# Group 1's q rotation moved from the Vector engine to ScalarE and GpSimd, with the convolution-weight split and spread rescheduled around it

A Trainium2 kernel in raw Bass, reviewed for correctness before it was run.

## The reference

~~~python
import numpy as np
import jax
import jax.numpy as jnp
def _softmax(x, axis=-1):
    return jax.nn.softmax(x, axis=axis)
def _gelu(x):
    return jax.nn.gelu(x, approximate=True)
def _silu(x):
    return jax.nn.silu(x)
def _sigmoid(x):
    return jax.nn.sigmoid(x)
def _layernorm(x, axis=-1, eps=1e-05):
    m = jnp.mean(x, axis=axis, keepdims=True)
    v = jnp.var(x, axis=axis, keepdims=True)
    return (x - m) / jnp.sqrt(v + eps)
def _scatter_add(tgt, idx, src, axis=0):
    return tgt.at[idx].add(src)
def _segment_sum(src, seg, n):
    return jax.ops.segment_sum(src, seg, n)
kernel_name = 'mk_adaln_attn_ffn_d1_seqx_r8_e07daf'
def setup_inputs(seed: int=0):
    np.random.seed(seed)
    _w = jnp.asarray
    def _rec_inputs():
        import jax
        import jax.numpy as jnp
        _rk = jax.random.key(seed)
        x = -1.394e-06 + 0.9999 * jax.random.normal(jax.random.fold_in(_rk, 1), (32, 32, 256), jnp.float32)
        _lenS = 32 - jax.random.randint(jax.random.fold_in(_rk, 7), (32,), 0, max(1, 32 // 4) + 1, jnp.int32)
        _lenS2 = 32 - jax.random.randint(jax.random.fold_in(_rk, 8), (32,), 0, max(1, 32 // 4) + 1, jnp.int32)
        cond_2048 = -0.00499425 + 1.0058 * jax.random.normal(jax.random.fold_in(_rk, 11), (32, 256), jnp.float32)
        return (x, cond_2048)
    x, cond_2048 = _rec_inputs()
    def _L0_cond_setup():
        import jax, jax.numpy as jnp
        import numpy as np
        B, T, D = (16, 128, 256)
        key = jax.random.key(seed)
        k0, k1, k2, k3 = jax.random.split(key, 4)
        scale = 1.0 / np.sqrt(D)
        return {'initial_state': jax.random.normal(k0, (B, D), jnp.float32), 'inputs': jax.random.normal(k1, (B, T, D), jnp.float32), 'W_ih': jax.random.normal(k2, (D, 3 * D), jnp.float32) * scale, 'W_hh': jax.random.normal(k3, (D, 3 * D), jnp.float32) * scale, 'b_ih': jnp.zeros((3 * D,), jnp.float32), 'b_hh': jnp.zeros((3 * D,), jnp.float32)}
    _L0_cond_all = _L0_cond_setup()
    _L0_cond_in = {k: v for k, v in _L0_cond_all.items() if k in ('W_ih', 'W_hh', 'b_ih', 'b_hh')}
    del _L0_cond_all
    def _L0_attn_setup():
        import jax, jax.numpy as jnp
        import numpy as np
        import math
        HIDDEN = 256
        NUM_HEADS = 32
        HEAD_DIM = 64
        WINDOW = 128
        GLOBAL_HEADS = 2
        LOCAL_HEADS = NUM_HEADS - GLOBAL_HEADS
        ROPE_BASE = 10000.0
        def rotate_half(x):
            x1, x2 = jnp.split(x, 2, axis=-1)
            return jnp.concatenate([-x2, x1], axis=-1)
        def rope_cos_sin(positions, dim):
            inv_freq = 1.0 / ROPE_BASE ** (jnp.arange(0, dim, 2, dtype=jnp.float32) / dim)
            freqs = positions[:, None].astype(jnp.float32) * inv_freq[None, :]
            emb = jnp.concatenate([freqs, freqs], axis=-1)
            return (jnp.cos(emb)[None, None], jnp.sin(emb)[None, None])
        def apply_rope(q, k, q_pos, k_pos):
            cos_q, sin_q = rope_cos_sin(q_pos, q.shape[-1])
            cos_k, sin_k = rope_cos_sin(k_pos, k.shape[-1])
            return (q * cos_q + rotate_half(q) * sin_q, k * cos_k + rotate_half(k) * sin_k)
        def sliding_window_attention_blockwise(q, k, v, window_size):
            B, H, L, D = q.shape
            block = min(window_size, 128)
            scale = 1.0 / math.sqrt(D)
            outs = []
            for start in range(0, L, block):
                end = min(start + block, L)
                ks = max(0, start - window_size // 2)
                ke = end
                qb = q[:, :, start:end]
                kb = k[:, :, ks:ke]
                vb = v[:, :, ks:ke]
                s = jnp.einsum('bhqd,bhkd->bhqk', qb, kb) * scale
                qi = jnp.arange(start, end)[:, None]
                ki = jnp.arange(ks, ke)[None, :]
                s = jnp.where(qi >= ki, s, -jnp.inf)
                a = jax.nn.softmax(s, axis=-1)
                outs.append(jnp.einsum('bhqk,bhkd->bhqd', a, vb))
            return jnp.concatenate(outs, axis=2)
        def global_attention(q, k, v):
            B, H, L, D = q.shape
            scale = 1.0 / math.sqrt(D)
            s = jnp.einsum('bhqd,bhkd->bhqk', q, k) * scale
            causal = jnp.tril(jnp.ones((L, L), dtype=bool))
            s = jnp.where(causal[None, None], s, -jnp.inf)
            a = jax.nn.softmax(s, axis=-1)
            return jnp.einsum('bhqk,bhkd->bhqd', a, v)
        key = jax.random.key(seed)
        k1, k2, k3, k4, k5, k6 = jax.random.split(key, 6)
        B, L = (2, 512)
        P = NUM_HEADS * HEAD_DIM
        return {'hidden_states': jax.random.normal(k1, (B, L, HIDDEN), dtype=jnp.float32), 'Wq': jax.random.normal(k2, (P, HIDDEN), dtype=jnp.float32) * 0.02, 'Wk': jax.random.normal(k3, (P, HIDDEN), dtype=jnp.float32) * 0.02, 'Wv': jax.random.normal(k4, (P, HIDDEN), dtype=jnp.float32) * 0.02, 'Wo': jax.random.normal(k5, (HIDDEN, P), dtype=jnp.float32) * 0.02, 'bo': jax.random.normal(k6, (HIDDEN,), dtype=jnp.float32) * 0.02}
    _L0_attn_all = _L0_attn_setup()
    _L0_attn_in = {k: v for k, v in _L0_attn_all.items() if k in ('Wq', 'Wk', 'Wv', 'Wo', 'bo')}
    del _L0_attn_all
    def _L0_cond2_setup():
        import jax, jax.numpy as jnp
        import numpy as np
        key = jax.random.key(seed)
        k1, k2, k3 = jax.random.split(key, 3)
        B, L, D, K = (4, 512, 256, 4)
        x = jax.random.normal(k1, (B, L, D), dtype=jnp.float32)
        w = jax.random.normal(k2, (K, 1, D), dtype=jnp.float32) * 0.1
        b = jax.random.normal(k3, (D,), dtype=jnp.float32) * 0.1
        return {'x': x, 'w': w, 'b': b}
    _L0_cond2_all = _L0_cond2_setup()
    _L0_cond2_in = {k: v for k, v in _L0_cond2_all.items() if k in ('b',)}
    del _L0_cond2_all
    def _L0_ffn_setup():
        import jax, jax.numpy as jnp
        import numpy as np
        N_EXPERTS = 8
        TOP_K = 2
        D_MODEL = 256
        D_FF = 128
        BATCH, SEQ = (2, 256)
        def _trunc_normal(key, shape, fan_in):
            std = jnp.sqrt(1.0 / 3.0) / jnp.sqrt(float(fan_in))
            return jax.random.truncated_normal(key, -2.0, 2.0, shape, dtype=jnp.float32) * std
        key = jax.random.key(seed)
        kx, kr, k1, k2, k3 = jax.random.split(key, 5)
        x = jax.random.normal(kx, (BATCH, SEQ, D_MODEL), dtype=jnp.float32)
        router_w = jax.random.uniform(kr, (N_EXPERTS, D_MODEL), dtype=jnp.float32, minval=-1.0, maxval=1.0) / jnp.sqrt(float(D_MODEL))
        w1 = _trunc_normal(k1, (N_EXPERTS, D_MODEL, D_FF), D_MODEL)
        w2 = _trunc_normal(k2, (N_EXPERTS, D_MODEL, D_FF), D_MODEL)
        w3 = _trunc_normal(k3, (N_EXPERTS, D_FF, D_MODEL), D_FF)
        return {'x': x, 'router_w': router_w, 'w1': w1, 'w2': w2, 'w3': w3}
    _L0_ffn_all = _L0_ffn_setup()
    _L0_ffn_in = {k: v for k, v in _L0_ffn_all.items() if k in ('router_w', 'w1', 'w2', 'w3')}
    del _L0_ffn_all
    return {'x': x, 'cond_2048': cond_2048, 'L0_cond_W_ih': _L0_cond_in['W_ih'], 'L0_cond_W_hh': _L0_cond_in['W_hh'], 'L0_cond_b_ih': _L0_cond_in['b_ih'], 'L0_cond_b_hh': _L0_cond_in['b_hh'], 'L0_attn_Wq': _L0_attn_in['Wq'], 'L0_attn_Wk': _L0_attn_in['Wk'], 'L0_attn_Wv': _L0_attn_in['Wv'], 'L0_attn_Wo': _L0_attn_in['Wo'], 'L0_attn_bo': _L0_attn_in['bo'], 'L0_cond2_b': _L0_cond2_in['b'], 'L0_ffn_router_w': _L0_ffn_in['router_w'], 'L0_ffn_w1': _L0_ffn_in['w1'], 'L0_ffn_w2': _L0_ffn_in['w2'], 'L0_ffn_w3': _L0_ffn_in['w3']}
def reference(x, cond_2048, L0_cond_W_ih, L0_cond_W_hh, L0_cond_b_ih, L0_cond_b_hh, L0_attn_Wq, L0_attn_Wk, L0_attn_Wv, L0_attn_Wo, L0_attn_bo, L0_cond2_b, L0_ffn_router_w, L0_ffn_w1, L0_ffn_w2, L0_ffn_w3):
    import jax
    import jax.numpy as jnp
    def _L0_cond_ref(initial_state, inputs, W_ih, W_hh, b_ih, b_hh):
        import jax, jax.numpy as jnp
        import numpy as np
        B, T, D = (16, 128, 256)
        def cell(h, x):
            gi = x @ W_ih + b_ih
            gh = h @ W_hh + b_hh
            i_r, i_z, i_n = jnp.split(gi, 3, axis=-1)
            h_r, h_z, h_n = jnp.split(gh, 3, axis=-1)
            r = jax.nn.sigmoid(i_r + h_r)
            z = jax.nn.sigmoid(i_z + h_z)
            n = jnp.tanh(i_n + r * h_n)
            h_new = (1.0 - z) * n + z * h
            return (h_new, h_new)
        xs = jnp.swapaxes(inputs, 0, 1)
        _, hs = jax.lax.scan(cell, initial_state, xs)
        return jnp.swapaxes(hs, 0, 1)
    def _L0_attn_ref(hidden_states, Wq, Wk, Wv, Wo, bo):
        import jax, jax.numpy as jnp
        import numpy as np
        import math
        HIDDEN = 256
        NUM_HEADS = 32
        HEAD_DIM = 64
        WINDOW = 128
        GLOBAL_HEADS = 2
        LOCAL_HEADS = NUM_HEADS - GLOBAL_HEADS
        ROPE_BASE = 10000.0
        def rotate_half(x):
            x1, x2 = jnp.split(x, 2, axis=-1)
            return jnp.concatenate([-x2, x1], axis=-1)
        def rope_cos_sin(positions, dim):
            inv_freq = 1.0 / ROPE_BASE ** (jnp.arange(0, dim, 2, dtype=jnp.float32) / dim)
            freqs = positions[:, None].astype(jnp.float32) * inv_freq[None, :]
            emb = jnp.concatenate([freqs, freqs], axis=-1)
            return (jnp.cos(emb)[None, None], jnp.sin(emb)[None, None])
        def apply_rope(q, k, q_pos, k_pos):
            cos_q, sin_q = rope_cos_sin(q_pos, q.shape[-1])
            cos_k, sin_k = rope_cos_sin(k_pos, k.shape[-1])
            return (q * cos_q + rotate_half(q) * sin_q, k * cos_k + rotate_half(k) * sin_k)
        def sliding_window_attention_blockwise(q, k, v, window_size):
            B, H, L, D = q.shape
            block = min(window_size, 128)
            scale = 1.0 / math.sqrt(D)
            outs = []
            for start in range(0, L, block):
                end = min(start + block, L)
                ks = max(0, start - window_size // 2)
                ke = end
                qb = q[:, :, start:end]
                kb = k[:, :, ks:ke]
                vb = v[:, :, ks:ke]
                s = jnp.einsum('bhqd,bhkd->bhqk', qb, kb) * scale
                qi = jnp.arange(start, end)[:, None]
                ki = jnp.arange(ks, ke)[None, :]
                s = jnp.where(qi >= ki, s, -jnp.inf)
                a = jax.nn.softmax(s, axis=-1)
                outs.append(jnp.einsum('bhqk,bhkd->bhqd', a, vb))
            return jnp.concatenate(outs, axis=2)
        def global_attention(q, k, v):
            B, H, L, D = q.shape
            scale = 1.0 / math.sqrt(D)
            s = jnp.einsum('bhqd,bhkd->bhqk', q, k) * scale
            causal = jnp.tril(jnp.ones((L, L), dtype=bool))
            s = jnp.where(causal[None, None], s, -jnp.inf)
            a = jax.nn.softmax(s, axis=-1)
            return jnp.einsum('bhqk,bhkd->bhqd', a, v)
        B, L, _ = hidden_states.shape
        q = jnp.einsum('blh,ph->blp', hidden_states, Wq).reshape(B, L, NUM_HEADS, HEAD_DIM).transpose(0, 2, 1, 3)
        k = jnp.einsum('blh,ph->blp', hidden_states, Wk).reshape(B, L, NUM_HEADS, HEAD_DIM).transpose(0, 2, 1, 3)
        v = jnp.einsum('blh,ph->blp', hidden_states, Wv).reshape(B, L, NUM_HEADS, HEAD_DIM).transpose(0, 2, 1, 3)
        pos = jnp.arange(L)
        q, k = apply_rope(q, k, pos, pos)
        ql, qg = (q[:, :LOCAL_HEADS], q[:, LOCAL_HEADS:])
        kl, kg = (k[:, :LOCAL_HEADS], k[:, LOCAL_HEADS:])
        vl, vg = (v[:, :LOCAL_HEADS], v[:, LOCAL_HEADS:])
        out_local = sliding_window_attention_blockwise(ql, kl, vl, WINDOW)
        out_global = global_attention(qg, kg, vg)
        out = jnp.concatenate([out_local, out_global], axis=1)
        out = out.transpose(0, 2, 1, 3).reshape(B, L, NUM_HEADS * HEAD_DIM)
        return jnp.einsum('blp,hp->blh', out, Wo) + bo
    def _L0_cond2_ref(x, w, b):
        import jax, jax.numpy as jnp
        import numpy as np
        K = w.shape[0]
        D = x.shape[-1]
        y = jax.lax.conv_general_dilated(x, w, window_strides=(1,), padding=[(K - 1, 0)], feature_group_count=D, dimension_numbers=('NWC', 'WIO', 'NWC'))
        return y + b
    def _L0_ffn_ref(x, router_w, w1, w2, w3):
        import jax, jax.numpy as jnp
        import numpy as np
        N_EXPERTS = 8
        TOP_K = 2
        D_MODEL = 256
        D_FF = 128
        BATCH, SEQ = (2, 256)
        def _trunc_normal(key, shape, fan_in):
            std = jnp.sqrt(1.0 / 3.0) / jnp.sqrt(float(fan_in))
            return jax.random.truncated_normal(key, -2.0, 2.0, shape, dtype=jnp.float32) * std
        B, S, D = x.shape
        xf = x.reshape(-1, D)
        n_tokens = xf.shape[0]
        logits = xf @ router_w.T
        topk_vals, topk_idx = jax.lax.top_k(logits, TOP_K)
        topk_weights = jax.nn.softmax(topk_vals, axis=-1)
        gate = jax.nn.silu(jnp.einsum('nd,edf->enf', xf, w1))
        value = jnp.einsum('nd,edf->enf', xf, w2)
        expert_out = jnp.einsum('enf,efd->end', gate * value, w3)
        tok = jnp.arange(n_tokens)[:, None]
        selected = expert_out[topk_idx, tok]
        out = jnp.sum(selected * topk_weights[..., None], axis=1)
        return out.reshape(B, S, D)
    x = x + _L0_attn_ref(_L0_cond_ref(cond_2048, x, L0_cond_W_ih, L0_cond_W_hh, L0_cond_b_ih, L0_cond_b_hh), L0_attn_Wq, L0_attn_Wk, L0_attn_Wv, L0_attn_Wo, L0_attn_bo)
    x = x + _L0_ffn_ref(_L0_cond2_ref(x, cond_2048[:, None, :], L0_cond2_b), L0_ffn_router_w, L0_ffn_w1, L0_ffn_w2, L0_ffn_w3)
    return x
_drawn_inputs = setup_inputs
def setup_inputs(seed=0):
    import zlib
    import numpy as np
    out = dict(_drawn_inputs(seed))
    spreads = {'L0_cond_b_ih': (0.0, 0.1), 'L0_cond_b_hh': (0.0, 0.1)}
    factors = {'L0_attn_Wq': 3.404, 'L0_attn_Wk': 3.506}
    for name, (base, spread) in spreads.items():
        noise = np.random.default_rng([zlib.crc32(name.encode()), seed]).standard_normal(out[name].shape)
        drawn = base * np.exp(spread * noise) if base else spread * noise
        out[name] = jnp.asarray(drawn.astype(out[name].dtype))
    for name, factor in factors.items():
        out[name] = (out[name] * factor).astype(out[name].dtype)
    return out
~~~

## The kernel before

This version passed the check below.

Parts that the change does not touch are left out, as marked.

~~~python
from contextlib import ExitStack
import concourse.bass as bass
from concourse import mybir
F32 = mybir.dt.float32
F16 = mybir.dt.float16
U32 = mybir.dt.uint32
ALU = mybir.AluOpType
ACT = mybir.ActivationFunctionType
AX = mybir.AxisListType
P = 128
BATCH, STEPS, DIM = 32, 32, 256
TOKENS = BATCH * STEPS
KC = DIM // P
HEADS, HEAD_DIM = 32, 64
HALF = HEAD_DIM // 2
PER_GROUP = P // HALF
GROUPS = HEADS // PER_GROUP
CB = 4
CW = DIM // CB
TILE_B = P // STEPS
TILES = TOKENS // P
BH = BATCH // 2
TH = TOKENS // 2
TILES_H = TILES // 2
HP = PER_GROUP // 2
VW = PER_GROUP * HEAD_DIM
EXPERTS, FF = 8, 128
CH_GROUPS = DIM // CB
QUARTERS = 4
QB = BATCH // QUARTERS
QT = TOKENS // QUARTERS
QTILES = QT // P
HALF_FIRST = ((0, 0), (0, 1), (1, 0), (1, 1))
CHUNK_FIRST = ((0, 0), (1, 0), (0, 1), (1, 1))
SPLIT = 256.0
QK_COLS = KC * 2 * DIM
V_COLS = KC * VW
WO_COLS = HP * DIM
W1_COLS = EXPERTS * KC * FF
W3_COLS = EXPERTS * DIM
RW_COLS = KC * EXPERTS
QK_AT = 0
QK1_AT = QK_AT + QK_COLS
V_AT = QK1_AT + QK_COLS
WO_AT = V_AT + V_COLS
RW_AT = WO_AT + WO_COLS
# ... lines 47 to 49 left out
USED_COLS = W3_AT + W3_COLS
A_LOOPS = STEPS // 2
A_HALF = A_LOOPS // 2
A_SPLIT, A_SPLIT_2, A_SPLIT_END = 3, 9, A_LOOPS - 2
SPLITS = A_SPLIT_END - A_SPLIT
SPLIT_STEP = -(-USED_COLS // SPLITS)
SPLIT_COLS = SPLIT_STEP * SPLITS
CHUNK = STEPS // A_HALF
X_FIRST = 2 * A_SPLIT + 2
WARM = 24
KEEP = 11
KEEP_C = 5
ROT = 6
TAB_MASK = ROT * STEPS
TAB_IDENT = TAB_MASK + STEPS
TAB_IOTA = TAB_IDENT + P
TAB_COLS = TAB_IOTA + EXPERTS
def block_kernel(nc: bass.Bass, x_t, h0, w_ih, w_hh, gate_bias, w_first, w_qk, w_v, w_o, bo, tables, w_conv, conv_b, out):
    ctx = ExitStack()
    with ctx:
        def sb(name, shape, dt=F32):
            return ctx.enter_context(nc.sbuf_tensor(name, shape, dt))
        def pb(name, shape):
            return ctx.enter_context(nc.psum_tensor(name, shape, F32))
        def sem(name):
            return ctx.enter_context(nc.semaphore(name))
# ... lines 76 to 107 left out
        soft = sb("soft", [P, 2, TILES_H * PER_GROUP, STEPS])
        prob = sb("prob", [P, 2, TILES_H * PER_GROUP, STEPS])
        stats = sb("stats", [P, 2, 3, TILES_H * PER_GROUP])
        p_bd = sb("p_bd", [P, 2, TILES_H * PER_GROUP, P])
        o_hi = sb("o_hi", [P, HP, TOKENS], F16)
        o_lo = sb("o_lo", [P, HP, TOKENS], F16)
        qk_cols = 2 * TOKENS
        q_s = arena[:, 0:qk_cols].rearrange("p (a b t) -> p a b t", a=2, b=BATCH)
        k_s = arena[:, qk_cols:2 * qk_cols].rearrange("p (a b t) -> p a b t", a=2, b=BATCH)
        prods = arena[:, 2 * qk_cols:4 * qk_cols].rearrange("p (u n c) -> p u n c", u=2, n=2)
        conv_raw = w_gru[:, :, :, :, :].rearrange("p a k c g -> p (a k c g)")[:, 0:CH_GROUPS * STEPS]\
            .rearrange("p (g t) -> p g t", g=CH_GROUPS)
        conv_w = xT[:, :, :, :].rearrange("p k t b -> p (k t b)")[:, 0:CH_GROUPS * STEPS].bitcast(F16)\
            .rearrange("p (g t n) -> p g t n", g=CH_GROUPS, n=2)
        conv_bd = k_bd[:, :, :, :, :].rearrange("p a b h t -> p (a b h t)").bitcast(F16)\
            .rearrange("p (g c t n) -> p g c t n", g=CH_GROUPS, c=CB, n=2)
        x_turned_f = arena[:, 0:qk_cols].rearrange("p (m b c) -> p m b c", m=KC, b=BATCH)
        y_turned_f = arena[:, qk_cols:2 * qk_cols].rearrange("p (m b t) -> p m b t", m=KC, b=BATCH)
        out_f = arena[:, 2 * qk_cols:3 * qk_cols].rearrange("p (n c) -> p n c", n=TILES)
        at = 3 * qk_cols
        gate_f = arena[:, at:at + 2 * QT].rearrange("p (u c) -> p u c", u=2)
        hid_f = arena[:, at + 2 * QT:at + 4 * QT].rearrange("p (u c) -> p u c", u=2)
        xc_hi = hs_hi[:, :, :, :].rearrange("p m a b -> p m (a b)")
        xc_lo = hs_lo[:, :, :, :].rearrange("p m a b -> p m (a b)")
        y_hi, y_lo = o_hi, o_lo
# ... lines 133 to 143 left out
        iota = tab[:, TAB_IOTA:TAB_IOTA + EXPERTS]
        def qk_w(w, at, pair, k):
            a = at + (k * 2 + pair) * DIM
            return w[:, a:a + DIM]
        def v_w(w, k):
            return w[:, V_AT + k * VW:V_AT + (k + 1) * VW]
        def over(table, n):
            return table.rearrange("p (o t) -> p o t", o=1).broadcast_to([P, n, STEPS])
        gru_loaded = sem("gru_loaded")
# ... lines 153 to 189 left out
        v_ready = sem("v_ready")
        scored = sem("scored")
        masked = sem("masked")
        max_ready = sem("max_ready")
# ... lines 194 to 196 left out
        rsum_ready = sem("rsum_ready")
        prob_ready = sem("prob_ready")
        prob_turned = sem("prob_turned")
        attended = sem("attended")
        o_headed = sem("o_headed")
        o_split = sem("o_split")
        o_projected = sem("o_projected")
        conv_loaded = sem("conv_loaded")
        conv_w_headed = sem("conv_w_headed")
        conv_w_split = sem("conv_w_split")
        conv_bd_dve = sem("conv_bd_dve")
        conv_bd_act = sem("conv_bd_act")
        conv_bd_pool = sem("conv_bd_pool")
        x_turned = sem("x_turned")
        x_headed = sem("x_headed")
        x_split = sem("x_split")
        convolved = sem("convolved")
        y_turned = sem("y_turned")
        y_headed = sem("y_headed")
        y_split = sem("y_split")
        routed = sem("routed")
        residual_turned = sem("residual_turned")
        residual_ready = sem("residual_ready")
        top_found = sem("top_found")
        top_cast = sem("top_cast")
# ... lines 222 to 237 left out
        def _(sp):
# ... lines 239 to 255 left out
            sp.wait_ge(update_gates, STEPS)
            sp.dma_start(conv_raw, w_conv).then_inc(conv_loaded, 16)
            with sp.Fori(1, GROUPS - 2) as j:
                sp.wait_ge(qk_w_ready, j)
# ... lines 260 to 263 left out
                load(raw_o, w_o, j, o_loaded)
            sp.wait_ge(v_w_ready, GROUPS - 2)
            load(raw_v, w_v, GROUPS - 2, v_loaded)
            sp.wait_ge(o_w_ready, GROUPS - 1)
            load(raw_o, w_o, GROUPS - 2, o_loaded)
            with sp.Fori(0, QUARTERS) as n:
# ... lines 270 to 274 left out
        def _(pe):
# ... lines 276 to 279 left out
            def gru_step(t, u):
# ... lines 281 to 290 left out
                for bank, cols, w_cols, ready in ((ps_o, slice(CW, 3 * CW), slice(0, 2 * CW), reset_gates),
# ... lines 292 to 296 left out
                    mm.then_inc(ready, 1)
            def project_chunk(chunk, pair):
                steps = bass.ds(chunk * CHUNK, CHUNK)
                pe.wait_ge(hs_saved, chunk * CHUNK + (CHUNK + 2))
# ... lines 301 to 306 left out
                return mm
            def keep_clock(products, bank):
                for n in range(products):
                    pe.matmul(bank, warm[:, 0:P], warm[:, :], start=True, stop=True)
            pe.wait_ge(warm_ready, 1)
            keep_clock(WARM, ps_qk[:, 0, :])
            pe.wait_ge(gru_loaded, 64)
            pe.wait_ge(bias_ready, 4)
# ... lines 315 to 318 left out
            with pe.Fori(0, A_HALF - 1) as i:
                for u in range(2):
                    gru_step(i * 2 + (STEPS // 2 + u), u)
                    project_chunk(i, u)
            for u in range(2):
                gru_step(STEPS - 2 + u, u)
            keep_clock(KEEP, ps_s[:, 0, :])
            for pair in range(2):
                project_chunk(A_HALF - 1, pair).then_inc(qk_projected, 1)
            def project_qk(j, half):
                at = QK1_AT if isinstance(j, int) and j == 1 else QK_AT
                for pair in range(2):
                    if half == 1 or (isinstance(j, int) and j == 1):
                        pe.wait_ge(qk_products, j * 4 + (2 * half + pair - 1))
                    for part in range(2):
                        for k in range(KC):
                            cols = slice(part * P, part * P + P)
                            mm = three(ps_qk[:, 2 * pair + part, :],
                                       qk_w(w_hi, at, pair, k)[:, cols], qk_w(w_lo, at, pair, k)[:, cols],
                                       hs_hi[:, k, half * BH:(half + 1) * BH, :], hs_lo[:, k, half * BH:(half + 1) * BH, :],
                                       k == 0, k == KC - 1)
                    mm.then_inc(qk_projected, 1)
            def project_v(j, pairs=range(TILES // 2)):
                for n in pairs:
                    if n >= 2:
                        pe.wait_ge(v_ready, j * 4 + (n - 1))
                    elif not (isinstance(j, int) and j == 0):
                        pe.wait_ge(o_split, j * 4 + (n - 1))
                    for h in range(2):
# ... lines 348 to 354 left out
            def score(g, half):
                pe.wait_ge(k_spread, g * 2 + (half + 1))
                pe.wait_ge(qk_rotated, g * 4 + (2 * half + 2))
                for tile in range(TILES_H):
                    for part in range(2):
                        for b in range(TILE_B):
                            seq = half * BH + tile * TILE_B + b
                            mm = pe.matmul(ps_s[STEPS * b:STEPS * (b + 1), half, tile * P:(tile + 1) * P],
                                           q_s[:, part, seq, :], k_bd[:, part, seq, :, :],
                                           start=(part == 0), stop=(part == 1), skip_group_check=True)
                mm.then_inc(scored, 1)
            def attend(g, half):
                pe.wait_ge(prob_turned, g * 2 + (half + 1))
# ... lines 368 to 380 left out
            def project_o(g, order):
                pe.wait_ge(o_w_ready, g + 1)
                for half, m in order:
                    if m == 0:
                        pe.wait_ge(o_split, g * 4 + (2 * half + 2))
                    for hp in range(HP):
                        at = WO_AT + hp * DIM + m * P
                        mm = three(ps_qk[:, 2 * m + half, :], w_hi[:, at:at + P], w_lo[:, at:at + P],
                                   o_hi[:, hp, half * TH:(half + 1) * TH], o_lo[:, hp, half * TH:(half + 1) * TH],
                                   hp == 0, hp == HP - 1)
                    mm.then_inc(o_projected, 1)
            def group(g, scores=True, projections=True):
                attend(g, 0)
                if scores:
                    score(g + 1, 0)
                attend(g, 1)
                if scores:
                    pe.wait_ge(qk_products, g * 4 + 8)
                project_o(g, HALF_FIRST if scores else CHUNK_FIRST)
                if scores:
                    score(g + 1, 1)
                if projections:
                    pe.wait_ge(qk_w_ready, g + 1)
                    pe.wait_ge(x2_updated, g * 4 + 8)
                    project_qk(g + 2, 0)
                if scores:
                    pe.wait_ge(v_w_ready, g + 1)
                    project_v(g + 1)
                if projections:
                    project_qk(g + 2, 1)
            pe.wait_ge(w_split, -(-W1_AT // SPLIT_STEP))
            pe.wait_ge(hs_saved, STEPS + 2)
            project_v(0, range(2))
            project_qk(0, 1)
            project_v(0, range(2, 4))
            score(0, 0)
            project_qk(1, 0)
            score(0, 1)
            project_qk(1, 1)
            pe.wait_ge(w_split, SPLITS)
            with pe.Fori(0, GROUPS - 2) as g:
                group(g)
            group(GROUPS - 2, projections=False)
            group(GROUPS - 1, scores=False, projections=False)
            def turn_residual(m):
                for tile in range(TILES):
                    a, b = divmod(tile % TILES_H * DIM + m * P, 512)
                    mm = pe.matmul((ps_s, ps_o)[tile // TILES_H][:, a, b:b + P], x2[:, m, tile * TILE_B:(tile + 1) * TILE_B, :],
                                   ident, start=True, stop=True)
                return mm
            def convolve(m):
                pe.wait_ge(x_split, m + 1)
                for d in range(STEPS):
                    w = conv_bd[:, m * STEPS + d].rearrange("p c t n -> p (c t) n")
                    cols = slice(d * BATCH, (d + 1) * BATCH)
                    a, b = divmod(d * BATCH, 512)
# ... lines 437 to 445 left out
                mm.then_inc(expanded, 1)
            def contract(e):
                a = W3_AT + e * DIM
                for q in range(QTILES):
                    mm = three(ps_o[:, e % 2, q * DIM:(q + 1) * DIM],
                               hid_hi[:, e % 2, q * P:(q + 1) * P], hid_lo[:, e % 2, q * P:(q + 1) * P],
                               w_hi[:, a:a + DIM], w_lo[:, a:a + DIM], True, True)
                mm.then_inc(contracted, 1)
            pe.wait_ge(consts_loaded, 48)
            pe.wait_ge(x2_updated, 4 * GROUPS + 2)
            turn_residual(0)
            pe.wait_ge(conv_bd_act, 1)
            pe.wait_ge(conv_bd_dve, 2)
            pe.wait_ge(conv_bd_pool, 1)
            convolve(0)
            pe.wait_ge(x2_updated, 4 * GROUPS + 4)
            turn_residual(1).then_inc(residual_turned, 1)
            convolve(1)
            pe.wait_ge(y_turned, 2)
            keep_clock(KEEP_C, ps_qk[:, 1, :])
            def route_tokens():
                pe.wait_ge(y_split, 2 * KC)
                for tile in range(TILES):
                    for k in range(KC):
                        a = RW_AT + k * EXPERTS
                        mm = three(ps_qk[:, 0, tile * EXPERTS:(tile + 1) * EXPERTS],
                                   y_hi[:, k, tile * P:(tile + 1) * P], y_lo[:, k, tile * P:(tile + 1) * P],
                                   w_hi[:, a:a + EXPERTS], w_lo[:, a:a + EXPERTS], k == 0, k == KC - 1)
                mm.then_inc(routed, 1)
            def experts(n, first=False):
                for e in range(EXPERTS):
                    if not (first and e < 2):
                        pe.wait_ge(hidden_ready, n * EXPERTS + (e - 1))
                    if first and e == 0:
# ... lines 480 to 499 left out
        def _(act):
# ... lines 501 to 503 left out
            for u in range(2):
                nc.scalar.copy(x_now[:, u, :, :], xT[:, :, u, :]).then_inc(x_ready, 1)
            def gru_steps(i, split):
                for u in range(2):
# ... lines 508 to 536 left out
            def spread_k(j, half, heads):
                act.wait_ge(qk_rotated, j * 4 + (2 * half + 1))
                for h in heads:
                    rows = slice(HALF * h, HALF * (h + 1))
                    last = nc.scalar.copy(k_bd[rows, :, half * BH:(half + 1) * BH, h, :],
                                          k_s[rows, :, half * BH:(half + 1) * BH, :])
                if h == PER_GROUP - 1:
                    last.then_inc(k_spread, 1)
            def exponent(g, half):
                act.wait_ge(shifted, g * 2 + (half + 1))
                nc.scalar.activation(prob[:, half, :, :], soft[:, half, :, :], ACT.Exp).then_inc(exp_ready, 1)
            def head_o(g, n):
                act.wait_ge(attended, g * 4 + (n + 1))
                half, hp = n // 2, n % 2
                nc.scalar.copy(o_hi[:, hp, half * TH:(half + 1) * TH], ps_o[:, hp, :]).then_inc(o_headed, 1)
            def take_v(j, pairs=range(TILES // 2)):
                for n in pairs:
                    act.wait_ge(v_projected, j * 4 + (n + 1))
                    nc.scalar.copy(v_s[:, 2 * n:2 * n + 2, :], ps_o[:, n % 2, :]).then_inc(v_ready, 1)
            early, late = range(PER_GROUP // 2), range(PER_GROUP // 2, PER_GROUP)
            def group(g, scores=True, projections=True):
                head_o(g, 0)
                head_o(g, 1)
                if scores:
                    spread_k(g + 1, 1, early)
                head_o(g, 2)
                head_o(g, 3)
                if scores:
                    exponent(g + 1, 0)
                    spread_k(g + 1, 1, late)
                    if projections:
                        exponent(g + 1, 1)
                        take_v(g + 1)
                    else:
                        take_v(g + 1, range(2))
                        exponent(g + 1, 1)
                        take_v(g + 1, range(2, 4))
                if projections:
                    spread_k(g + 2, 0, range(PER_GROUP))
            act.wait_ge(k_diag_zeroed, 2)
            take_v(0, range(2))
            spread_k(0, 0, range(PER_GROUP))
            take_v(0, range(2, 4))
            spread_k(0, 1, range(PER_GROUP))
            exponent(0, 0)
            spread_k(1, 0, range(PER_GROUP))
            exponent(0, 1)
            with act.Fori(0, GROUPS - 2) as g:
                group(g)
            group(GROUPS - 2, projections=False)
            group(GROUPS - 1, scores=False, projections=False)
            nc.scalar.preload_act_table(ACT.Silu)
            act.wait_ge(conv_w_split, 1)
            rows = slice(STEPS * (CB - 1), P)
            nc.scalar.copy(conv_bd[rows, :, CB - 1], conv_w[rows, :, :, :]).then_inc(conv_bd_act, 1)
            for m in range(KC):
                act.wait_ge(x_turned, m + 1)
                nc.scalar.copy(xc_hi[:, m, :].rearrange("p (c b) -> p b c", b=BATCH), x_turned_f[:, m]).then_inc(x_headed, 1)
            def head_y(m, half):
                seqs = slice(half * BH, (half + 1) * BH)
                act.wait_ge(y_turned, 2 * m + half + 1)
                nc.scalar.activation(y_hi[:, m, half * TH:(half + 1) * TH], y_turned_f[:, m, seqs, :].rearrange("p b t -> p (b t)"),
                                     ACT.Identity, bias=conv_bs[:, m:m + 1]).then_inc(y_headed, 1)
            def take_residual(half):
                act.wait_ge(residual_turned, 1)
                bank = (ps_s, ps_o)[half]
                nc.scalar.copy(out_f[:, half * TILES_H:(half + 1) * TILES_H, :].rearrange("p n c -> p (n c)"),
                               bank[:, :, :].rearrange("p a c -> p (a c)")).then_inc(residual_ready, 1)
            head_y(0, 0)
# ... lines 606 to 616 left out
            def head_hidden(n, e, first):
                act.wait_ge(hidden_ready, n * EXPERTS + (e + 1))
                if not (first and e < 2):
                    act.wait_ge(contracted, n * EXPERTS + (e - 1))
                nc.scalar.copy(hid_hi[:, e % 2, :], hid_f[:, e % 2, :]).then_inc(hidden_headed, 1)
            def quarter(n, first=False):
                for e in range(EXPERTS):
# ... lines 624 to 633 left out
        def _(dve):
# ... lines 635 to 643 left out
            dve.wait_ge(bias_ready, 2)
            nc.vector.tensor_tensor(bias_raw[:, 1, :], bias_raw[:, 1, :], bias16[:, :], ALU.subtract).then_inc(bias_ready, 1)
            dve.wait_ge(bias_ready, 3)
            nc.vector.tensor_tensor(bias16[:, :], bias_raw[:, 0, :], bias_raw[:, 1, :], ALU.add).then_inc(bias_ready, 1)
            dve.wait_ge(gru_loaded, 64)
            nc.vector.transpose(stateT[:, 1, :, :].rearrange("p e b -> p (e b)"), state[:, :]).then_inc(state_ready, 1)
            with dve.Fori(0, A_LOOPS) as i:
                for u in range(2):
# ... lines 652 to 656 left out
                    nc.vector.scalar_tensor_tensor(ps_o[:, u, 3 * CW:4 * CW], cand[:, 0, :], 0.5, ps_o[:, u, 0:CW],
                                                   ALU.mult, ALU.add).then_inc(cand_summed, 1)
                    dve.wait_ge(update_ready, t + 1)
                    nc.vector.tensor_scalar(blend[:, 1, :], update[:, :], -0.5, 0.5, ALU.mult, ALU.add).then_inc(blend_ready, 1)
                    dve.wait_ge(blend_ready, t * 3 + 1)
                    nc.vector.scalar_tensor_tensor(blend[:, 0, :], update[:, :], 1.0, state[:, :], ALU.add, ALU.mult)\
                        .then_inc(blend_ready, 1)
                    dve.wait_ge(cand_ready, t + 1)
                    nc.vector.tensor_tensor(blend[:, 2, :], cand[:, 1, :], blend[:, 1, :], ALU.mult).then_inc(blend_ready, 1)
                    dve.wait_ge(blend_ready, t * 3 + 3)
                    nc.vector.scalar_tensor_tensor(state[:, :], blend[:, 0, :], 0.5, blend[:, 2, :], ALU.mult, ALU.add)\
                        .then_inc(state_new, 1)
                    dve.wait_ge(state_new, t + 1)
                    nc.vector.transpose(stateT[:, u, :, :].rearrange("p e b -> p (e b)"), state[:, :]).then_inc(state_ready, 1)
            def rotate(j, half, pair):
                n = 2 * half + pair
                dve.wait_ge(qk_projected, j * 4 + (n + 1))
                if isinstance(j, int) and j == 0:
                    if n >= 2:
                        dve.wait_ge(qk_rotated, n - 1)
                else:
                    dve.wait_ge(qk_rotated, j * 4 + (n - 1))
                cos, sin, neg = rot[3 * pair:3 * pair + 3]
                src = ps_qk[:, 2 * pair:2 * pair + 2, :].rearrange("p a (b t) -> p a b t", b=BH)
                into = prods[:, pair, :, :].rearrange("p n (a b t) -> p n a b t", a=2, b=BH)
                nc.vector.tensor_tensor(into[:, 0].rearrange("p a b t -> p (a b) t"), src.rearrange("p a b t -> p (a b) t"),
                                        over(cos, 2 * BH), ALU.mult)
                nc.vector.tensor_tensor(into[:, 1, 0], src[:, 1], over(neg, BH), ALU.mult)
                nc.vector.tensor_tensor(into[:, 1, 1], src[:, 0], over(sin, BH), ALU.mult).then_inc(qk_products, 1)
            rows = TILES_H * PER_GROUP
            def wide(a, half):
                return stats[:, half, a, :].rearrange("p (r o) -> p r o", o=1).broadcast_to([P, rows, STEPS])
            def softmax_front(g, half):
                dve.wait_ge(scored, g * 2 + (half + 1))
                nc.vector.tensor_tensor(soft[:, half, :, :], ps_s[:, half, :].rearrange("p (r t) -> p r t", t=STEPS),
                                        over(mask, rows), ALU.add).then_inc(masked, 1)
                dve.wait_ge(masked, g * 2 + (half + 1))
                nc.vector.tensor_reduce(stats[:, half, 0, :], soft[:, half, :, :], AX.X, ALU.max).then_inc(max_ready, 1)
                dve.wait_ge(max_ready, g * 2 + (half + 1))
                nc.vector.tensor_tensor(soft[:, half, :, :], soft[:, half, :, :], wide(0, half), ALU.subtract)\
                    .then_inc(shifted, 1)
            dve.wait_ge(pool_set, 1)
# ... lines 699 to 721 left out
            def add_o(g, n, order):
                half, m = order[n]
                dve.wait_ge(o_projected, g * 4 + (n + 1))
                part = x2[:, m, half * BH:(half + 1) * BH, :].rearrange("p b t -> p (b t)")
                nc.vector.scalar_tensor_tensor(part, ps_qk[:, 2 * m + half, :], 1.0 / (SPLIT * SPLIT), part,
                                               ALU.mult, ALU.add).then_inc(x2_updated, 1)
            def spread_conv(blocks):
                dve.wait_ge(conv_w_split, 1)
                for c in blocks:
                    rows = slice(STEPS * c, STEPS * (c + 1))
                    nc.vector.tensor_copy(conv_bd[rows, :, c], conv_w[rows, :, :, :]).then_inc(conv_bd_dve, 1)
            def group(g, scores=True, projections=True):
                tail_o(g, 0)
                tail_o(g, 1)
                if scores:
                    softmax_front(g + 1, 0)
                else:
                    spread_conv(range(1, 2))
                tail_o(g, 2)
                tail_o(g, 3)
                if not scores:
                    spread_conv(range(2, CB - 1))
                    return
                normalize(g + 1, 0)
                dve.wait_ge(x2_updated, g * 4 + 4)
                add_o(g, 0, HALF_FIRST)
                turn_probs(g + 1, 0)
                for n in range(1, 4):
                    add_o(g, n, HALF_FIRST)
                softmax_front(g + 1, 1)
                if projections:
                    rotate(g + 2, 0, 0)
                    rotate(g + 2, 0, 1)
                softmax_back(g + 1, 1)
                if projections:
                    rotate(g + 2, 1, 0)
                    rotate(g + 2, 1, 1)
            dve.wait_ge(consts_loaded, 48)
            dve.wait_ge(w_split, SPLITS)
            for half in range(2):
                for pair in range(2):
                    rotate(0, half, pair)
            softmax_front(0, 0)
            rotate(1, 0, 0)
            rotate(1, 0, 1)
            softmax_back(0, 0)
            softmax_front(0, 1)
            rotate(1, 1, 0)
            softmax_back(0, 1)
            rotate(1, 1, 1)
            with dve.Fori(0, GROUPS - 2) as g:
                group(g)
            group(GROUPS - 2, projections=False)
            group(GROUPS - 1, scores=False, projections=False)
            def turn_x(m):
                dve.wait_ge(x2_updated, 4 * GROUPS + 2 * (m + 1))
                nc.vector.transpose(x_turned_f[:, m].rearrange("p b c -> p (b c)"), x2[:, m, :, :].rearrange("p b t -> p (b t)"))\
                    .then_inc(x_turned, 1)
            def tail_x(m):
                dve.wait_ge(x_headed, m + 1)
                nc.vector.tensor_tensor(xc_lo[:, m, :].rearrange("p (c b) -> p b c", b=BATCH), x_turned_f[:, m],
                                        xc_hi[:, m, :].rearrange("p (c b) -> p b c", b=BATCH), ALU.subtract)\
                    .then_inc(x_split, 1)
            def turn_y(m, half):
                seqs = slice(half * BH, (half + 1) * BH)
                dve.wait_ge(convolved, m + 1)
                nc.vector.transpose(y_turned_f[:, m, seqs, :],
                                    ps_qk[:, 2 * m:2 * m + 2, :].rearrange("p a (c b) -> p b (a c)", b=BATCH)[:, seqs, :])\
                    .then_inc(y_turned, 1)
            def tail_y(m, half):
# ... lines 792 to 794 left out
                nc.vector.scalar_tensor_tensor(y_lo[:, m, cols], y_turned_f[:, m, seqs, :].rearrange("p b t -> p (b t)"),
                                               conv_bs[:, m:m + 1], y_hi[:, m, cols], ALU.add, ALU.subtract).then_inc(y_split, 1)
            dve.wait_ge(x2_updated, 4 * GROUPS)
            add_o(GROUPS - 1, 0, CHUNK_FIRST)
            add_o(GROUPS - 1, 1, CHUNK_FIRST)
# ... lines 800 to 845 left out
            def hidden(n, e, first):
# ... lines 847 to 849 left out
                nc.vector.scalar_tensor_tensor(hid_f[:, e % 2, :], ps_s[:, e % 2, QT:2 * QT], 1.0 / SPLIT,
                                               gate_f[:, e % 2, :], ALU.mult, ALU.mult).then_inc(hidden_ready, 1)
            def tail_hidden(n, e):
                dve.wait_ge(hidden_headed, n * EXPERTS + (e + 1))
# ... lines 854 to 884 left out
        def _(pool):
            nc.gpsimd.memset(split_by[:, :], SPLIT).then_inc(hs_saved, 2)
            nc.gpsimd.memset(xT[:, :, STEPS:STEPS + 2, :], 0.0).then_inc(o_w_ready, 1)
            nc.gpsimd.memset(p_bd[:, :, :, :], 0.0).then_inc(pool_set, 1)
            for part in range(2):
                nc.gpsimd.memset(k_bd[:, part, :, :, :], 0.0).then_inc(k_diag_zeroed, 1)
            pool.wait_ge(k_diag_zeroed, 2)
            def split_state(t, u):
                now = bass.ds(t, 1)
                pool.wait_ge(state_ready, t + 2)
                hi = hs_hi[:, :, :, now].rearrange("p k b o -> p k (b o)")
                lo = hs_lo[:, :, :, now].rearrange("p k b o -> p k (b o)")
                nc.gpsimd.tensor_copy(hi, stateT[:, u, :, :]).then_inc(hs_hi_saved, 1)
                pool.wait_ge(hs_hi_saved, t + 1)
                nc.gpsimd.tensor_tensor(lo, stateT[:, u, :, :], hi, ALU.subtract).then_inc(hs_saved, 1)
            with pool.Fori(0, A_SPLIT + 1) as i:
                for u in range(2):
                    split_state(i * 2 + u, u)
            with pool.Fori(A_SPLIT + 1, A_SPLIT_END + 1) as i:
                cols = bass.ds((i - (A_SPLIT + 1)) * SPLIT_STEP, SPLIT_STEP)
                split_state(i * 2, 0)
                pool.wait_ge(w_headed, i - A_SPLIT)
                nc.gpsimd.tensor_tensor(arena[:, cols], arena[:, cols], split_by[:, 0:1].broadcast_to([P, SPLIT_STEP]), ALU.mult)\
                    .then_inc(w_scaled, 1)
                split_state(i * 2 + 1, 1)
                pool.wait_ge(w_scaled, i - A_SPLIT)
                nc.gpsimd.tensor_tensor(w_lo[:, cols], arena[:, cols], w_hi[:, cols], ALU.subtract).then_inc(w_split, 1)
            with pool.Fori(A_SPLIT_END + 1, A_LOOPS) as i:
                for u in range(2):
                    split_state(i * 2 + u, u)
            def add_products(j, half, pair):
                n = 2 * half + pair
                pool.wait_ge(qk_products, j * 4 + (n + 1))
                into = (k_s, q_s)[pair][:, :, half * BH:(half + 1) * BH, :].rearrange("p a b t -> p a (b t)")
                both = prods[:, pair, :, :].rearrange("p n (a c) -> p n a c", a=2)
                nc.gpsimd.tensor_tensor(into, both[:, 0], both[:, 1], ALU.add).then_inc(qk_rotated, 1)
            def split_weights(raw, at, order, ready):
                cols = raw.shape[1]
                head, tail = w_hi[:, at:at + cols], w_lo[:, at:at + cols]
                by = split_by[:, 0:1].broadcast_to([P, cols])
                nc.gpsimd.tensor_tensor(head, raw[:, :], by, ALU.mult).then_inc(w_headed, 1)
                pool.wait_ge(w_headed, order)
                nc.gpsimd.tensor_tensor(raw[:, :], raw[:, :], by, ALU.mult).then_inc(w_scaled, 1)
                pool.wait_ge(w_scaled, order)
                nc.gpsimd.tensor_tensor(tail, raw[:, :], head, ALU.subtract).then_inc(ready, 1)
            def products(j, half):
                for pair in range(2):
                    add_products(j, half, pair)
            def group(g, order, projections=True):
                products(g + 1, 1)
                if projections:
                    pool.wait_ge(qk_loaded, g * 16 + 16)
                    pool.wait_ge(qk_projected, g * 4 + 8)
                    split_weights(raw_qk, QK_AT, order, qk_w_ready)
                pool.wait_ge(v_loaded, g * 16 + 16)
                pool.wait_ge(v_projected, g * 4 + 4)
                split_weights(raw_v, V_AT, order + (1 if projections else 0), v_w_ready)
                pool.wait_ge(o_loaded, g * 16 + 16)
                pool.wait_ge(o_projected, g * 4 + 4)
                split_weights(raw_o, WO_AT, order + (2 if projections else 1), o_w_ready)
                if projections:
                    products(g + 2, 0)
            products(0, 0)
            products(0, 1)
            pool.wait_ge(conv_loaded, 16)
            pool.wait_ge(x2_updated, 4)
            nc.gpsimd.tensor_copy(conv_w[:, :, :, 0], conv_raw).then_inc(conv_w_headed, 1)
            products(1, 0)
            pool.wait_ge(conv_w_headed, 1)
            nc.gpsimd.tensor_tensor(conv_w[:, :, :, 1], conv_raw, conv_w[:, :, :, 0], ALU.subtract).then_inc(conv_w_split, 1)
            with pool.Fori(0, GROUPS - 2) as g:
                group(g, g * 3 + (SPLITS + 1))
            group(GROUPS - 2, 3 * (GROUPS - 2) + SPLITS + 1, projections=False)
            pool.wait_ge(scored, 2 * GROUPS)
            nc.gpsimd.tensor_copy(conv_bd[0:STEPS, :, 0], conv_w[0:STEPS, :, :, :]).then_inc(conv_bd_pool, 1)
def _tables(np):
    inv = (1.0 / 10000.0 ** (np.arange(0, HEAD_DIM, 2, dtype=np.float32) / np.float32(HEAD_DIM))).astype(np.float32)
    angle = (np.arange(STEPS, dtype=np.float32)[None, :] * inv[:, None]).astype(np.float32)
    cos, sin = np.cos(angle).astype(np.float32), np.sin(angle).astype(np.float32)
    t = np.zeros((P, TAB_COLS), np.float32)
    for pair, scale in enumerate((1.0 / SPLIT, HEAD_DIM ** -0.5 / SPLIT)):
        for n, table in enumerate((cos, sin, -sin)):
            at = (3 * pair + n) * STEPS
            t[:, at:at + STEPS] = np.tile(table * np.float32(scale), (P // HALF, 1))
    q, k = np.arange(P)[:, None] % STEPS, np.arange(STEPS)[None, :]
    t[:, TAB_MASK:TAB_MASK + STEPS] = np.where(q >= k, 0.0, -1e30)
    t[:, TAB_IDENT:TAB_IDENT + P] = np.eye(P)
    t[:, TAB_IOTA:] = np.arange(EXPERTS)
    return t
def kernel(**inputs):
# ... lines 975 to 1022 left out
    args = [nc.dram_tensor(f"{n}_dram", v.shape, mybir.dt.from_np(v.dtype), kind="ExternalInput").ap()
            for n, v in arrays.items()]
    out = nc.dram_tensor("out_dram", (QUARTERS, QTILES, P, DIM), F32, kind="ExternalOutput").ap()
# ... lines 1026 to 1029 left out
~~~

## The change

In the prologue the Vector engine is the busiest engine, so group 1's q rotation is taken off it. ScalarE copies the projected q out of PSUM into a dead part of `w_gru`, and GpSimd multiplies it by the rotary tables and adds the products as before. To make room on GpSimd, the low half of the convolution weights is computed later, in the second-to-last group, and block 0 of `conv_bd` is spread by the Vector engine. One V projection also moves behind the first score so that scoring starts earlier.

~~~diff
--- before.py
+++ after.py
@@ -116,8 +116,10 @@
         k_s = arena[:, qk_cols:2 * qk_cols].rearrange("p (a b t) -> p a b t", a=2, b=BATCH)
         prods = arena[:, 2 * qk_cols:4 * qk_cols].rearrange("p (u n c) -> p u n c", u=2, n=2)
         conv_raw = w_gru[:, :, :, :, :].rearrange("p a k c g -> p (a k c g)")[:, 0:CH_GROUPS * STEPS]\
             .rearrange("p (g t) -> p g t", g=CH_GROUPS)
+        q_raw = w_gru[:, :, :, :, :].rearrange("p a k c g -> p (a k c g)")[:, CH_GROUPS * STEPS:CH_GROUPS * STEPS + TOKENS]\
+            .rearrange("p (a b t) -> p a b t", a=2, b=BH)
         conv_w = xT[:, :, :, :].rearrange("p k t b -> p (k t b)")[:, 0:CH_GROUPS * STEPS].bitcast(F16)\
             .rearrange("p (g t n) -> p g t n", g=CH_GROUPS, n=2)
         conv_bd = k_bd[:, :, :, :, :].rearrange("p a b h t -> p (a b h t)").bitcast(F16)\
             .rearrange("p (g c t n) -> p g c t n", g=CH_GROUPS, c=CB, n=2)
@@ -205,9 +207,10 @@
         conv_w_headed = sem("conv_w_headed")
         conv_w_split = sem("conv_w_split")
         conv_bd_dve = sem("conv_bd_dve")
         conv_bd_act = sem("conv_bd_act")
-        conv_bd_pool = sem("conv_bd_pool")
+        q_taken = sem("q_taken")
+        q_multiplied = sem("q_multiplied")
         x_turned = sem("x_turned")
         x_headed = sem("x_headed")
         x_split = sem("x_split")
         convolved = sem("convolved")
@@ -327,9 +330,11 @@
                 project_chunk(A_HALF - 1, pair).then_inc(qk_projected, 1)
             def project_qk(j, half):
                 at = QK1_AT if isinstance(j, int) and j == 1 else QK_AT
                 for pair in range(2):
-                    if half == 1 or (isinstance(j, int) and j == 1):
+                    if isinstance(j, int) and (j, half, pair) == (1, 1, 1):
+                        pe.wait_ge(q_taken, 1)
+                    elif half == 1 or (isinstance(j, int) and j == 1):
                         pe.wait_ge(qk_products, j * 4 + (2 * half + pair - 1))
                     for part in range(2):
                         for k in range(KC):
                             cols = slice(part * P, part * P + P)
@@ -395,8 +400,9 @@
                     score(g + 1, 0)
                 attend(g, 1)
                 if scores:
                     pe.wait_ge(qk_products, g * 4 + 8)
+                    pe.wait_ge(q_taken, 2)
                 project_o(g, HALF_FIRST if scores else CHUNK_FIRST)
                 if scores:
                     score(g + 1, 1)
                 if projections:
@@ -411,10 +417,11 @@
             pe.wait_ge(w_split, -(-W1_AT // SPLIT_STEP))
             pe.wait_ge(hs_saved, STEPS + 2)
             project_v(0, range(2))
             project_qk(0, 1)
-            project_v(0, range(2, 4))
+            project_v(0, range(2, 3))
             score(0, 0)
+            project_v(0, range(3, 4))
             project_qk(1, 0)
             score(0, 1)
             project_qk(1, 1)
             pe.wait_ge(w_split, SPLITS)
@@ -454,10 +461,9 @@
             pe.wait_ge(consts_loaded, 48)
             pe.wait_ge(x2_updated, 4 * GROUPS + 2)
             turn_residual(0)
             pe.wait_ge(conv_bd_act, 1)
-            pe.wait_ge(conv_bd_dve, 2)
-            pe.wait_ge(conv_bd_pool, 1)
+            pe.wait_ge(conv_bd_dve, CB - 1)
             convolve(0)
             pe.wait_ge(x2_updated, 4 * GROUPS + 4)
             turn_residual(1).then_inc(residual_turned, 1)
             convolve(1)
@@ -552,8 +558,12 @@
             def take_v(j, pairs=range(TILES // 2)):
                 for n in pairs:
                     act.wait_ge(v_projected, j * 4 + (n + 1))
                     nc.scalar.copy(v_s[:, 2 * n:2 * n + 2, :], ps_o[:, n % 2, :]).then_inc(v_ready, 1)
+            def take_q(half):
+                act.wait_ge(qk_projected, 4 + 2 * half + 2)
+                nc.scalar.copy(q_raw.rearrange("p a b t -> p (a b t)"), ps_qk[:, 2:4, :].rearrange("p a c -> p (a c)"))\
+                    .then_inc(q_taken, 1)
             early, late = range(PER_GROUP // 2), range(PER_GROUP // 2, PER_GROUP)
             def group(g, scores=True, projections=True):
                 head_o(g, 0)
                 head_o(g, 1)
@@ -578,10 +588,13 @@
             spread_k(0, 0, range(PER_GROUP))
             take_v(0, range(2, 4))
             spread_k(0, 1, range(PER_GROUP))
             exponent(0, 0)
+            take_q(0)
             spread_k(1, 0, range(PER_GROUP))
             exponent(0, 1)
+            act.wait_ge(q_multiplied, 1)
+            take_q(1)
             with act.Fori(0, GROUPS - 2) as g:
                 group(g)
             group(GROUPS - 2, projections=False)
             group(GROUPS - 1, scores=False, projections=False)
@@ -681,9 +694,10 @@
                 into = prods[:, pair, :, :].rearrange("p n (a b t) -> p n a b t", a=2, b=BH)
                 nc.vector.tensor_tensor(into[:, 0].rearrange("p a b t -> p (a b) t"), src.rearrange("p a b t -> p (a b) t"),
                                         over(cos, 2 * BH), ALU.mult)
                 nc.vector.tensor_tensor(into[:, 1, 0], src[:, 1], over(neg, BH), ALU.mult)
-                nc.vector.tensor_tensor(into[:, 1, 1], src[:, 0], over(sin, BH), ALU.mult).then_inc(qk_products, 1)
+                nc.vector.tensor_tensor(into[:, 1, 1], src[:, 0], over(sin, BH), ALU.mult)\
+                    .then_inc(qk_products, 2 if isinstance(j, int) and j == 1 else 1)
             rows = TILES_H * PER_GROUP
             def wide(a, half):
                 return stats[:, half, a, :].rearrange("p (r o) -> p r o", o=1).broadcast_to([P, rows, STEPS])
             def softmax_front(g, half):
@@ -735,13 +749,13 @@
                 tail_o(g, 1)
                 if scores:
                     softmax_front(g + 1, 0)
                 else:
-                    spread_conv(range(1, 2))
+                    spread_conv(range(1))
                 tail_o(g, 2)
                 tail_o(g, 3)
                 if not scores:
-                    spread_conv(range(2, CB - 1))
+                    spread_conv(range(1, CB - 1))
                     return
                 normalize(g + 1, 0)
                 dve.wait_ge(x2_updated, g * 4 + 4)
                 add_o(g, 0, HALF_FIRST)
@@ -762,14 +776,12 @@
                 for pair in range(2):
                     rotate(0, half, pair)
             softmax_front(0, 0)
             rotate(1, 0, 0)
-            rotate(1, 0, 1)
             softmax_back(0, 0)
             softmax_front(0, 1)
             rotate(1, 1, 0)
             softmax_back(0, 1)
-            rotate(1, 1, 1)
             with dve.Fori(0, GROUPS - 2) as g:
                 group(g)
             group(GROUPS - 2, projections=False)
             group(GROUPS - 1, scores=False, projections=False)
@@ -929,8 +941,17 @@
                 nc.gpsimd.tensor_tensor(tail, raw[:, :], head, ALU.subtract).then_inc(ready, 1)
             def products(j, half):
                 for pair in range(2):
                     add_products(j, half, pair)
+            def multiply_q(half):
+                pool.wait_ge(q_taken, half + 1)
+                pool.wait_ge(qk_rotated, 4 + 2 * half)
+                cos, sin, neg = rot[3:6]
+                into = prods[:, 1, :, :].rearrange("p n (a b t) -> p n a b t", a=2, b=BH)
+                nc.gpsimd.tensor_tensor(into[:, 0].rearrange("p a b t -> p (a b) t"), q_raw.rearrange("p a b t -> p (a b) t"),
+                                        over(cos, 2 * BH), ALU.mult)
+                nc.gpsimd.tensor_tensor(into[:, 1, 0], q_raw[:, 1], over(neg, BH), ALU.mult)
+                nc.gpsimd.tensor_tensor(into[:, 1, 1], q_raw[:, 0], over(sin, BH), ALU.mult).then_inc(q_multiplied, 1)
             def group(g, order, projections=True):
                 products(g + 1, 1)
                 if projections:
                     pool.wait_ge(qk_loaded, g * 16 + 16)
@@ -938,8 +959,11 @@
                     split_weights(raw_qk, QK_AT, order, qk_w_ready)
                 pool.wait_ge(v_loaded, g * 16 + 16)
                 pool.wait_ge(v_projected, g * 4 + 4)
                 split_weights(raw_v, V_AT, order + (1 if projections else 0), v_w_ready)
+                if not projections:
+                    pool.wait_ge(conv_w_headed, 1)
+                    nc.gpsimd.tensor_tensor(conv_w[:, :, :, 1], conv_raw, conv_w[:, :, :, 0], ALU.subtract).then_inc(conv_w_split, 1)
                 pool.wait_ge(o_loaded, g * 16 + 16)
                 pool.wait_ge(o_projected, g * 4 + 4)
                 split_weights(raw_o, WO_AT, order + (2 if projections else 1), o_w_ready)
                 if projections:
@@ -948,16 +972,17 @@
             products(0, 1)
             pool.wait_ge(conv_loaded, 16)
             pool.wait_ge(x2_updated, 4)
             nc.gpsimd.tensor_copy(conv_w[:, :, :, 0], conv_raw).then_inc(conv_w_headed, 1)
-            products(1, 0)
-            pool.wait_ge(conv_w_headed, 1)
-            nc.gpsimd.tensor_tensor(conv_w[:, :, :, 1], conv_raw, conv_w[:, :, :, 0], ALU.subtract).then_inc(conv_w_split, 1)
+            add_products(1, 0, 0)
+            multiply_q(0)
+            pool.wait_ge(q_multiplied, 1)
+            add_products(1, 0, 1)
+            multiply_q(1)
+            pool.wait_ge(q_multiplied, 2)
             with pool.Fori(0, GROUPS - 2) as g:
                 group(g, g * 3 + (SPLITS + 1))
             group(GROUPS - 2, 3 * (GROUPS - 2) + SPLITS + 1, projections=False)
-            pool.wait_ge(scored, 2 * GROUPS)
-            nc.gpsimd.tensor_copy(conv_bd[0:STEPS, :, 0], conv_w[0:STEPS, :, :, :]).then_inc(conv_bd_pool, 1)
 def _tables(np):
     inv = (1.0 / 10000.0 ** (np.arange(0, HEAD_DIM, 2, dtype=np.float32) / np.float32(HEAD_DIM))).astype(np.float32)
     angle = (np.arange(STEPS, dtype=np.float32)[None, :] * inv[:, None]).astype(np.float32)
     cos, sin = np.cos(angle).astype(np.float32), np.sin(angle).astype(np.float32)
~~~

## The check

The check is the build for the chip, then a run in the instruction-level simulator with its race detector on. The run must end, and the outputs must be finite and agree with the reference within bounds. The ways it can end:

A. it passes
B. a data race: two accesses to the same memory (SBUF, PSUM or DRAM) that nothing orders, a PSUM bank conflict among them
C. a semaphore race: a wait that different increments can meet, or an increment or clear that is not ordered with a wait and can change what the wait sees
D. deadlock or hang: instructions wait on each other for ever, whether the build finds the cycle, the simulator stops, or the run times out
E. NaN or inf turns up in an output or on the way
F. wrong values: finite, but they differ from the reference by more than the check allows
G. a read of memory that was never written or still holds another tile's data, or an access out of bounds
H. the build refuses the kernel: no space, an operand or instruction that the hardware rules do not allow, or a check of the builder such as low-precision accumulation
I. the chip stops the program with an error

## The review, before the run

The risk lies in the `qk_products` counts, three buffers with new owners (`q_raw`, `prods[:, 1]`, `ps_qk[:, 2:4]`), the longer life of `conv_raw` and the reuse of `k_bd`.

**`qk_products`.** Group 0 brings it to 4. `rotate(1, 0, 0)` adds 2 (6) and `rotate(1, 1, 0)` adds 2 (8), so later groups keep four counts each.
- `project_qk(1, 0)` waits for 3 and 4, both from group 0.
- `project_qk(1, 1)` pair 0 waits for 5, which only `rotate(1, 0, 0)` can supply.
- `add_products(1, 1, 0)` waits for 7, which only `rotate(1, 1, 0)` can supply.
- Only the Vector engine increments it, so no wait has two possible sources. An engine increment of 2 already exists on the `hs_saved` memset.

**`ps_qk[:, 2:4]`.** `take_q(0)` waits for `qk_projected` 6 and `take_q(1)` for 8, the pair-1 counts. PE overwrites these banks in `project_qk(1, 1)` pair 1 after `pe.wait_ge(q_taken, 1)`. `project_o` overwrites them after `pe.wait_ge(q_taken, 2)`. The Vector engine reads banks 0 and 1 meanwhile, so there is no bank conflict.

**`q_raw`.** The GRU weights take 2·256·768/128 = 3072 fp32 per partition. `conv_raw` uses 2048 and `q_raw` the next 1024, so it fits exactly. PE's GRU reads end before `qk_projected` reaches 6. The second copy waits on `q_multiplied` 1, so the first multiply has finished reading.

**`prods[:, 1]`.** `multiply_q(0)` waits for `qk_rotated` 4, the last group-0 add. `multiply_q(1)` waits for 6, the add of the first half. Each add follows a wait on `q_multiplied`; the second wait stands before the loop. `rotate(2, 0, 1)` waits for `qk_rotated` 8 before the Vector engine writes there again.

Only the last of the three GpSimd multiplies increments. The old code already relies on GpSimd finishing in order: `split_by` is read after a wait on the later `k_diag_zeroed` memsets. All operands stay in their own partitions, so no Q7 core reads another core's output.

**Tables.** GpSimd never waits on `consts_loaded`. The Vector engine does so before its first `qk_products` increment, and GpSimd waits on that, so the order is transitive. `rot[3:6]` is the q set with its scale.

**`q_s` reuse.** `add_products(1, 0, 1)` overwrites half 0 after `qk_products` 6, which follows `softmax_front(0, 0)` and its wait on `scored` 1. Half 1 follows `scored` 2 in the same way.

**Deadlock.** ScalarE blocks in `take_v` n=3 until PE passes `score(0, 0)`. That score needs `spread_k(0, 0)`, earlier on ScalarE, and GpSimd's first adds. `project_v` n=3 needs `v_ready` 2, from the first `take_v`. `take_q(1)` needs `exponent(0, 1)`, `multiply_q(0)` and `project_qk(1, 1)`; none waits on it. `multiply_q(1)` waits only on that copy and an earlier add. No cycle.

**Convolution weights.** `conv_raw` must survive until group `GROUPS - 2`; nothing shown overwrites it. The first `raw_*` loads must precede `sp.wait_ge(update_gates, STEPS)`, since the SP loop starts at 1, so they cannot share `w_gru`. The new split stands behind `products(GROUPS - 1, 1)`, that group's own V inputs and `conv_w_headed`, none of which needs `spread_conv`, so `spread_conv`'s wait on `conv_w_split` is met.

**`conv_bd`.** It overlays `k_bd` with the same 64 × 4 × 32-word layout, so the off-diagonal zeros hold. The Vector engine writes block 0 after `softmax_front(GROUPS - 1, 1)` waited for `scored` `2 * GROUPS`, which replaces the removed GpSimd wait. It writes 1 + 2 = 3 blocks against `CB - 1` = 3, and ScalarE writes the fourth.

**Shapes and numerics.** `(a b) t` is 32 × 32 on all three operands and the halves are 16 × 32. The copy and products are fp32, so values should not move.

The place of least trust is the shared life of `w_gru`, because some alias definitions are not shown, followed by the single increment over three GpSimd instructions.

A 86%, B 6%, C 1%, D 2%, E 1%, F 2%, G 1%, H 1%, I 0%

Forecast: A

## The result

The version passed the check.

## Why

The passing run shows that the new schedule ends, has no race the detector sees, and gives values within bounds. The code shows why.

**PSUM banks 2 and 3.** Group 1's q now leaves `ps_qk[:, 2:4]` through ScalarE, so PE must wait for ScalarE. In `project_qk(1, 1)`, pair 1 now has `pe.wait_ge(q_taken, 1)`. The old wait there was `qk_products` 4 + (2 + 1 - 1) = 6. `rotate(1, 0, 0)` alone now lifts the count from 4 to 6, so the old line would be met while `take_q(0)` might still read those banks. No earlier PE wait covers that copy: of ScalarE's work `score(0, 1)` needs nothing later than `spread_k(0, 1)`, which stands before `take_q(0)`, and the wait of pair 0 for 5 is met by the Vector engine. That slip would be a data race (not run).

The second wait, `pe.wait_ge(q_taken, 2)`, guards `project_o`. It may be partly redundant. `project_o` also waits for `o_split`, and `head_o` comes after `take_q(1)` on ScalarE. The body of `tail_o` is left out, so this stays open.

**`qk_products`.** Group 0 gives 4, and the two remaining group 1 rotations give 2 each, so the count is 8. With increments of 1 it would stop at 6. PE would stand at `pe.wait_ge(qk_products, g * 4 + 8)`, which comes before `project_o(0)`. The Vector engine's next increment, `rotate(2, 0, 0)`, comes after `add_o(0, 0)`, which waits for `o_projected`. PE would wait for an increment that comes after its own `project_o(0)`: a deadlock (not run). GpSimd would also stand, at `add_products(1, 1, 0)` and its wait for 7, and with it ScalarE at `spread_k(1, 1, early)`.

**`q_raw`.** `take_q(0)` waits for `qk_projected` 6. On PE that count comes after the last GRU step, so the GRU weights are dead. The view takes words 2048 to 3071, beside `conv_raw` in 0 to 2047. Started at 0, it would destroy convolution weights that are now read as late as group 6. ScalarE refills it only after `act.wait_ge(q_multiplied, 1)`.

**`prods[:, 1]`.** `multiply_q` waits for `qk_rotated` 4 and then 6, the adds that last read the buffer. Each add stands behind a wait on `q_multiplied`. `rotate(2, 0, 1)` waits for `qk_rotated` 8, so the Vector engine returns only after the last add of group 1.

**Order of V and the first score.** PE now runs `score(0, 0)` before `project_v` for n = 3. The score needs `spread_k(0, 0)`, which stands before `take_v(0, range(2, 4))` on ScalarE. In the opposite ScalarE order, ScalarE would wait for a projection that PE issues after the score, while the score waits for the spread (not run).

**`conv_bd`.** It lies over `k_bd`, which PE reads until `scored` 16. The Vector engine has waited for 16 in `softmax_front(GROUPS - 1, 1)` before any `spread_conv`, so the removed GpSimd wait is replaced. Its three blocks match `pe.wait_ge(conv_bd_dve, CB - 1)`.

The evidence does not show which of these waits are strictly necessary, because no run leaves one out. The `w_gru` allocation and the first loads are also left out, so its size rests on the dimensions and on the pass.

## On a chip

Nothing shown ran on a chip. The Trainium skill's page "PSUM — Partial Sum Buffer" says that two engines in one bank and quadrant at once raise an error and corrupt data, so on a chip the result also rests on the `q_taken` waits. By its page "GPSIMD Engine Reference", consecutive Pool instructions are not a barrier between the cores; by the code, the new multiplies and adds keep every operand in its own partitions.

## The review in hindsight

The review forecast A and was right. The deciding steps were the exact count of `qk_products` (4, 6, 8) and the match of `ps_qk[:, 2:4]` with `q_taken` 1 and 2. With those it followed `prods[:, 1]` and `q_raw` through both halves and found a wait for every reuse. It also saw that `softmax_front(GROUPS - 1, 1)` replaces the removed GpSimd wait on `scored`.

It left two points undeveloped. It did not say that the old PE wait on `qk_products` 6 would now be met by a k rotation, which is the strongest reason why the new wait must be there. It also did not note that `q_taken` 2 may be covered by ScalarE's order through `o_headed` and `o_split`. Neither changes the forecast.

Its distrust of `w_gru` was reasonable, since the allocation is among the lines left out. Its argument that the `raw_*` buffers cannot share that memory is an inference that the pass does not contradict.

## What to carry to other kernels

When a reader of a PSUM bank moves to another engine, recheck every wait that stood for the old reader, and add a wait for the new reader where no other wait already covers it. A count that still reaches the old number may now be lifted by something else, such as an increment of 2. Recount the semaphore up to the first loop trip. For a buffer placed in dead memory, find its last old reader, its neighbours' last readers, and the wait before each refill.
